# A change to a kernel

A Trainium2 kernel in raw Bass. Each change is traced through the code before it is run; then its result is given, and at the end why.

## The inputs

From the reference program:

~~~python
kernel_name = 'mk_sandwich_d2_jaxref_r8_255d4e'
~~~

The reference program's inputs, by name, type and shape:

~~~text
L0_attn_hidden_states: float32 [2, 1024, 256]
L0_attn_slope_rate: float32 [16, 1, 1]
L0_attn_w_qkv: float32 [6144, 256]
L0_attn_w_gate: float32 [2048, 256]
L0_attn_w_out: float32 [256, 2048]
L0_attn_norm_w: float32 [2048]
L0_ffn_gate_w: float32 [16, 256]
L0_ffn_w_gate_up: float32 [16, 256, 352]
L0_ffn_w_down: float32 [16, 176, 256]
L0_ffn_shared_gate_up: float32 [256, 704]
L0_ffn_shared_down: float32 [352, 256]
L1_attn_Wq: float32 [256, 256]
L1_attn_bq: float32 [256]
L1_attn_Wk: float32 [256, 32]
L1_attn_bk: float32 [32]
L1_attn_Wv: float32 [256, 32]
L1_attn_bv: float32 [32]
L1_attn_Wo: float32 [256, 256]
L1_attn_bo: float32 [256]
L1_ffn_w_gate_up: float32 [2048, 256]
L1_ffn_w_down: float32 [256, 1024]
~~~

## The kernel

This version passes the check below. Parts that the changes do not touch are left out, as marked.

~~~python
import math
import numpy as np
import concourse.bass as bass
from concourse import mybir
from concourse.alu_op_type import AluOpType as ALU
from contextlib import ExitStack
F32 = mybir.dt.float32
F32R = mybir.dt.float32r
BF16, F16 = mybir.dt.bfloat16, mybir.dt.float16
I32 = mybir.dt.int32
ACT = mybir.ActivationFunctionType
AX = mybir.AxisListType
P = 128
BATCH, SEQ, HID = 2, 1024, 256
TOK = BATCH * SEQ
TT = TOK // P
KT = HID // P
SEG = 512
# ... lines 19 to 24 left out
DMA = 16
# ... lines 26 to 34 left out
class Scope:
# ... lines 36 to 53 left out
    def sb(self, name, shape, dt=F32):
        if name in self.row_names:
            first, self.row_used = self.row_used, self.row_used + math.prod(shape[1:])
            part = self.row[:, first:self.row_used]
            if len(shape) == 4:
                part = part.rearrange("p (a b c) -> p a b c", a=shape[1], b=shape[2])
            return part
# ... lines 61 to 118 left out
class Norms:
# ... lines 120 to 233 left out
    def dve_first(self, dve, chain, arrived):
        at = slice(TPS, 2 * TPS)
        for j in range(TPS):
            dve.wait_ge(arrived[j], DMA)
# ... lines 238 to 304 left out
class AttentionOutput:
# ... lines 306 to 332 left out
        at = self.columns(g)
# ... lines 334 to 337 left out
        at = self.columns(g)
# ... lines 339 to 342 left out
        at = self.columns(g)
# ... lines 344 to 347 left out
        at = self.columns(g)
        act.wait_ge(self.spread_ready, g + 1)
        act.activation(self.root[:, at], self.spread[:, at], ACT.Sqrt).then_inc(self.root_ready, 1)
    def pe_turn(self, pe, g, banks):
        pe.wait_ge(self.spread_ready, g + 1)
        for half in range(2):
            for i in range(2):
                for f in range(KT):
                    at = slice((2 * half + i) * P, (2 * half + i + 1) * P)
                    last = pe.transpose(banks[half][:, i * HID + f * P:i * HID + (f + 1) * P], self.keep.acc[:, g, f, at], self.keep.ident[:])
            last.then_inc(self.back, 1)
    def act_take(self, act, g, banks):
        act.wait_ge(self.factor_ready, g + 1)
        for half in range(2):
            act.wait_ge(self.back, 2 * g + half + 1)
            for i in range(2):
                t = g * TPS + 2 * half + i
                last = act.activation(self.y[:, t, :], banks[half][:, i * HID:(i + 1) * HID], ACT.Copy, scale=self.factor[:, t:t + 1])
            last.then_inc(self.y_ready, 1)
def linear_attention(nc, keep, x, slope, w_pairs, wout_pairs, norm_w, output, after):
    with Scope(nc, "lin") as c:
# ... lines 369 to 373 left out
        two = lambda n, dt=F32: c.sb(n, [P, 2, SEG], dt)
# ... lines 375 to 384 left out
        q_mm, k_mm, v_mm, g_mm, t_mm, s_mm, d_mm, o_mm, w_mm = (sem(n + "_mm") for n in "qkvgtsdow")
# ... lines 386 to 400 left out
        def pe_pass(pe, hp, first, last_pass=False):
# ... lines 402 to 424 left out
            for seg in range(SEGS):
# ... lines 426 to 453 left out
                for b in range(2):
# ... lines 455 to 464 left out
                    last.then_inc(v_mm, 1)
# ... lines 466 to 526 left out
        HALVES = (slice(0, 512), slice(512, 1024))
# ... lines 528 to 543 left out
        def act_split(act, hp):
            act.wait_ge(raw_in, DMA * (hp + 1))
            for half in HALVES:
                act.activation(w_hi[:, :, half], raw[:, :, half], ACT.Copy).then_inc(w_hi_done, 1)
# ... lines 548 to 550 left out
        def act_pass(act, hp, first, last):
            for seg in range(SEGS):
# ... lines 553 to 561 left out
                for b in range(2):
                    act.wait_ge(v_mm, 2 * t + 1 + b)
# ... lines 564 to 623 left out
        def dve_split_half(dve, hp, n):
            dve.wait_ge(w_hi_done, 2 * hp + 1 + n)
            half = HALVES[n]
            dve.tensor_tensor(w_lo[:, :, half], raw[:, :, half], w_hi[:, :, half].bitcast(F32), ALU.subtract).then_inc(w_lo_done, 1)
# ... lines 628 to 630 left out
        def accumulate(dve, t, seg):
            for f in range(KT):
                dve.wait_ge(w_mm, 2 * t + 1 + f)
                part = keep.acc[:, seg, f, :]
                dve.tensor_tensor(part, part, bank[4 + f][:], ALU.add).then_inc(acc_sb, 1)
        def dve_pass(dve, hp, first, last, chain, norms_chain=None):
            for seg in range(SEGS):
# ... lines 638 to 658 left out
                if closing:
# ... lines 660 to 663 left out
                    after.dve_late_stats(dve, norms_chain, "y", seg - 1, lambda half: dve.wait_ge(output.y_ready, 2 * seg - 1 + half))
# ... lines 665 to 703 left out
        def pool_pass(pool, hp, first, last=False):
            for seg in range(SEGS):
# ... lines 706 to 712 left out
                part = keep.squares[:, seg * SEG:(seg + 1) * SEG]
                for a in range(2):
# ... lines 715 to 718 left out
                    pool.tensor_tensor(part, part, sq[:, a, :], ALU.add).then_inc(squares_sb, 1)
# ... lines 720 to 814 left out
class Affine:
# ... lines 816 to 821 left out
    def statistics(self, dve, chain, tiles, g, half):
        js = (2 * half, 2 * half + 1)
# ... lines 824 to 848 left out
class AddNorm:
# ... lines 850 to 854 left out
    def statistics(self, dve, chain, g, half):
        self.affine.statistics(dve, chain, self.y[:, g * TPS:(g + 1) * TPS, :], g, half)
# ... lines 857 to 870 left out
        a, at = self.affine, slice(2 * h, 2 * h + 2)
# ... lines 872 to 921 left out
class TurnNorm:
# ... lines 923 to 926 left out
    def statistics(self, dve, chain, g, half):
        self.affine.statistics(dve, chain, self.keep.x[:, g * TPS:(g + 1) * TPS, :], g, half)
# ... lines 929 to 1137 left out
def feed_forward(nc, keep, y, before, turn, fetched, out):
    with Scope(nc, "ffn") as c:
# ... lines 1140 to 1144 left out
        after = AddNorm(c, keep, "after", y, None, keep.last_added)
# ... lines 1146 to 1149 left out
        with nc.Block() as block:
# ... lines 1151 to 1179 left out
            def _(dve):
# ... lines 1181 to 1183 left out
                for half in range(2):
                    before.statistics(dve, chain, 1, half)
# ... lines 1186 to 1295 left out
        self.before, self.every = c.sb("before", [P, P], BF16), c.sb("every", [P, P], BF16)
# ... lines 1297 to 1320 left out
        made, upto, before = self.made, self.upto, self.before
# ... lines 1322 to 1413 left out
        left, one, weight = ((self.score, self.ones[:, 0], self.keep.weight1), (self.rest, self.ones[:, 1], self.keep.weight2))[n]
# ... lines 1415 to 1449 left out
        both = rest.rearrange("p (b t) e -> p b t e", b=1).broadcast_to([P, 2, TT, NE])
# ... lines 1451 to 1642 left out
def experts(nc, keep, expert_down, tokens_x, sorted_y):
    y, output, norms, w_up, w_down, gate_w, expert_up = keep.route
    with Scope(nc, "route") as c:
# ... lines 1646 to 1657 left out
        with nc.Block() as block:
# ... lines 1659 to 1688 left out
            def _(dve):
                chain = Chain(dve, own)
                norms.dve_late_stats(dve, chain, "x", L - 1)
                norms.dve_late_stats(dve, chain, "y", L, lambda half: dve.wait_ge(output.y_ready, 2 * L + half + 1))
# ... lines 1693 to 1788 left out
def moe_keep(keep, c):
# ... lines 1790 to 1795 left out
    keep.arrived = [c.sem(f"arrived{t}") for t in range(TT)]
    keep.xs_in = [c.sem(f"xs_in{b}") for b in range(4)]
    keep.k_moved = [c.sem(f"k_moved{b}") for b in range(BATCH)]
# ... lines 1799 to 1805 left out
WH, WD, WG, WIN = 16, 16, 2, 32
REP = WH // WG
STEP = WIN // 2
USED = SEQ // WIN * STEP + STEP
WPAIRS = SEQ // WIN // 2
GD = WG * WD
RR = REP // 4
class WindowWeights:
    def __init__(self, c):
# ... lines 1815 to 1818 left out
        self.bq, self.bkv = sb("bq", [P, RR]), sb("bkv", [2 * GD, 1])
        self.zero, self.arrived, self.split_hi, self.split_lo = (c.sem(n) for n in ("wkv_zero", "win_arrived", "win_split_hi", "win_split_lo"))
    def sp_load(self, sp, w):
        loads = [(self.wq[:], w["Wq"].rearrange("(k p) n -> p k n", p=P))]
        loads += [(self.wkv[:, :, n * GD:(n + 1) * GD], w[name].rearrange("(k p) n -> p k n", p=P)) for n, name in enumerate(("Wk", "Wv"))]
        loads += [(self.bkv[n * GD:(n + 1) * GD, :], w[name]) for n, name in enumerate(("bk", "bv"))]
# ... lines 1825 to 1828 left out
        for to, source in loads:
            sp.dma_start(to, source).then_inc(self.arrived, DMA)
    def pool_zero(self, pool):
        pool.memset(self.wkv[:], 0.0).then_inc(self.zero, 1)
    def act_high(self, act):
        act.wait_ge(self.arrived, self.loads * DMA)
# ... lines 1835 to 1842 left out
PER_BATCH = TT // BATCH
class GroupNorm:
# ... lines 1845 to 1858 left out
    def part(self, k, i):
# ... lines 1860 to 1876 left out
    def dve_apply(self, dve, k, tiles, done):
        dve.wait_ge(self.affine_ready[k], 1)
        for i in tiles:
            dve.tensor_scalar(self.part(k, i), self.source(k)[:, self.tiles[i], :], self.mean_var[k][:, i, 0:1], self.scale[k][:, i:i + 1],
                              ALU.subtract, ALU.mult).then_inc(done, 1)
    def act_apply(self, act, k, tiles):
        act.wait_ge(self.affine_ready[k], 2)
        for i in tiles:
            act.activation(self.part(k, i), self.source(k)[:, self.tiles[i], :], ACT.Identity,
# ... lines 1886 to 1918 left out
    def dve_x_by_tile(self, dve, chain):
        for i in range(self.n + 1):
            if i < self.n:
                dve.wait_ge(self.z_ready["y"], i + 1)
                xs = self.keep.x[:, self.tiles[i], :]
                dve.tensor_tensor(xs, xs, self.part("y", i), ALU.add).then_inc(self.added, 1)
# ... lines 1925 to 1936 left out
    def pe_turn(self, pe, banks):
        for j in range(TPS):
            self.pe_wait_x(pe, j)
            for k in range(KT):
                last = pe.transpose(banks[k][:, j * P:(j + 1) * P], self.part("x", j)[:, k * P:(k + 1) * P], self.keep.ident[:])
                if j == TPS - 1:
                    last.then_inc(self.turned, 1)
    def pe_turn_tail(self, pe, bank):
        self.pe_wait_x(pe, TPS)
        for k in range(KT):
            last = pe.transpose(bank[:, k * TAIL_ROWS:(k + 1) * TAIL_ROWS], self.part("x", TPS)[0:TAIL_ROWS, k * P:(k + 1) * P],
# ... lines 1948 to 1950 left out
        at, _ = self.columns()
# ... lines 1952 to 1960 left out
        at, _ = self.columns()
# ... lines 1962 to 1965 left out
        at = self.columns()[1]
# ... lines 1967 to 1969 left out
    keep.sorted_y = sorted_y
def window_attention(nc, keep, y, weights, before, turn, fetched, w):
    with Scope(nc, "tail") as c:
        sb = c.sb
        sorted_y = keep.sorted_y
        q3 = sb("q3", [P, RR, WPAIRS, 4, WIN])
        sb("rest_of_split", [P, 256])
        bank = c.banks(8)
        net = Swiglu(nc, c, keep, y, bank, SHARED, SHARED_EARLY, keep.shared)
        net.split_before = True
        oP = sb("oP", [P, BATCH, RR, WPAIRS * 2 * WIN])
        spare = sb("spare", [P, TPS, HID])[:]
        own, pool_own, taken = c.sem("own"), c.sem("pool_own"), c.sem("taken")
        turned = bank[6:8]
        turn.banks = turned
        RING, AHEAD = 8, 3
        got = keep.acc[:].rearrange("p s k t -> p (s k t)").rearrange("p (b r f) -> p b r f", b=2, r=RING)
        z = {"y": [spare, before.z[:, 0:1, :]], "x": [turn.z, before.z[:, 1:2, :]]}
        power, powered, table = sb("power", [P, USED_TILES]), c.sem("powered"), sb("table", [P, 1])
        zero, zero_made = sb("zero", [P, 1]), c.sem("zero_made")
        used = [GroupNorm(c, f"used{b}", keep, y, list(range(b * PER_BATCH, b * PER_BATCH + USED_TILES)), z, True, power, True, (2, 3) if b == 0 else ()) for b in range(BATCH)]
        rest = [GroupNorm(c, f"rest{b}", keep, y, list(range(b * PER_BATCH + USED_TILES, (b + 1) * PER_BATCH)), z, False, power) for b in range(BATCH)]
        ORDER = [t for group in used + rest for t in group.tiles]
        STEPS = [(g, j) for g in range(SHARED_EARLY, SEGS) for j in range(net.J)]
        arrived = keep.arrived
        wq_hi, wq_lo, wkv_hi, wkv_lo = weights.wq_hi, weights.wq_lo, weights.wkv_hi, weights.wkv_lo
        wo, bo, bq, bkv = weights.wo, weights.bo, weights.bq, weights.bkv
        qT = sb("qT", [P, BATCH, RR, USED])
        kvT = keep.squares[0:2 * GD, 0:BATCH * USED].rearrange("p (b t) -> p b t", b=BATCH)
        q2 = sb("q2", [P, REP, WPAIRS * WIN])
        k2 = keep.more.rearrange("p (h g n) -> p h g n", h=2, g=WG)
        VS = 2 * GD + 2 * WG
        v2 = sb("v2", [P, BATCH, WPAIRS, VS])
        vdup = oP[:, 1].rearrange("p r n -> p (r n)").rearrange("p (m h g k) -> p m h g k", m=WPAIRS, h=2, g=WG)
        less, prob = ([a[:, x, :] for x in range(2)] for a in (net.silu, net.h))
        pT, raw_o = [sb(f"pT{x}", [P, SEG])[:] for x in range(2)], [sb(f"raw_o{x}", [P, 4, VS])[:] for x in range(2)]
        most, inv = ([sb(f"{n}{x}", [P, SEG // WIN]) for x in range(2)] for n in ("most", "inv"))
        o = [sb(f"o{x}", [P, 4 * 2 * GD])[:] for x in range(2)]
        k_zero, v_zero, v_one = keep.k_zero, keep.v_zero, keep.v_one
        vdup_sb, oP_sb = (c.sem(n) for n in ("vdup", "oP"))
        q3_sb = [c.sem(f"q3_{n}") for n in range(BATCH * RR)]
        q_mm, kv_mm, v_mm, q_sb, kv_sb, v_sb = (c.sem(n) for n in ("q_mm", "kv_mm", "v_mm", "q_sb", "kv_sb", "v_sb"))
        s_mm, most_sb, less_sb, prob_sb, t_mm, pT_sb, o_mm, raw_o_sb, inv_sb, o_sb, y_mm, y_sb = (
            c.sem(n) for n in ("s_mm", "most", "less", "prob", "t_mm", "pT", "o_mm", "raw_o", "inv", "o", "y_mm", "y_done"))
        k_moved, q_moved = keep.k_moved, [c.sem(f"q_moved{n}") for n in range(BATCH * RR)]
        HALF = USED // 2
        JOBS = [(b, rr, mq) for b in range(BATCH) for mq in range(4) for rr in range(RR)]
        NJ, NB = len(JOBS), len(JOBS) // BATCH
        kv_bank, q_bank, v_bank, tail_bank = (bank[0:2], turned), (bank[2:4], turned), (bank[5], bank[7]), (bank[2], bank[5])
        rows = lambda b, half, n=1: slice(b * 2 * GD + half * GD, b * 2 * GD + (half + n) * GD)
        by_window = lambda a: a.rearrange("p (w k) -> p w k", k=WIN)
        spread_w = lambda a: a.rearrange("p (w o) -> p w o", o=1).broadcast_to([P, SEG // WIN, WIN])
        pair = lambda n: JOBS[n][0] * TT // 4 + JOBS[n][2]
        PARTS = (slice(0, 4), slice(4, WPAIRS))
        def arranged(n, part):
            b, rr = n // RR, n % RR
            return (q3[rows(b, 0, 2), rr, PARTS[part]].rearrange("p m r q -> p r m q"),
                    q2[rows(b, 0, 2), rr * 4:rr * 4 + 4, :].rearrange("p r (m q) -> p r m q", q=WIN)[:, :, PARTS[part], :])
        def move_q(eng, b, rr, rs):
            eng.wait_ge(q_sb, 2 * (b * RR + rr) + 2)
            for r in rs:
                for half in range(2):
                    eng.dma_start(q2[rows(b, half), rr * 4 + r, :],
                                  qT[r * GD:(r + 1) * GD, b, rr, half * STEP:half * STEP + WPAIRS * WIN]).then_inc(q_moved[b * RR + rr], DMA)
        def value_blocks(b):
            for half in range(2):
                for g in range(WG):
                    at = (half * WG + g) * WIN
                    col = half * GD + g * WD
                    yield (v2[at:at + WIN, b, :, col:col + WD],
                           v_bank[b][at:at + WIN, :].rearrange("p (m n) -> p m n", n=GD)[:, :, g * WD:(g + 1) * WD])
        with nc.Block() as block:
            @block.sync
            def _(sp):
                weights.sp_load(sp, w)
                sp.wait_ge(k_zero, 1)
                for b in range(BATCH):
                    sp.wait_ge(kv_sb, 2 * b + 2)
                    for half in range(2):
                        for g in range(WG):
# ... lines 2050 to 2062 stand in the diff
                chain = Chain(pool, pool_own)
                weights.pool_zero(pool)
                for norm in (before, turn):
                    pool.memset(norm.affine.power[:], -0.5).then_inc(norm.affine.powered, 1)
                pool.memset(zero[:], 0.0).then_inc(zero_made, 1)
                pool.memset(power[:], -0.5).then_inc(powered, 1)
                pool.wait_ge(powered, 1)
# ... lines 2070 to 2075 stand in the diff
                        pool.wait_ge(taken, n - RING + 1)
                    if n >= AHEAD:
                        pool.wait_ge(arrived[ORDER[n - AHEAD]], 2 * DMA)
                    for x, slot in enumerate((keep.slot1, keep.slot2)):
                        pool.indirect_dma_start(out=got[:, x, n % RING, :], out_offset=None, in_=sorted_y,
                                                in_offset=bass.IndirectOffsetOnAxis(ap=slot[:, t:t + 1], axis=0)).then_inc(arrived[t], DMA)
                    if n == 5:
                        a.pool_scale(pool, chain, "y")
                    if n == 6:
                        a.pool_scale(pool, chain, "x")
                c0.pool_scale(pool, chain, "y")
                for n in range(NJ):
                    pool.wait_ge(raw_o_sb, n + 1)
                    pool.wait_ge(inv_sb, n + 1)
                    if n >= 2:
                        pool.wait_ge(oP_sb, n - 1)
                    pool.tensor_tensor(o[n % 2].rearrange("p (j i d) -> p j i d", j=4, d=WD), raw_o[n % 2][:, :, 0:2 * GD].rearrange("p j (i d) -> p j i d", d=WD),
                                       inv[n % 2][:].rearrange("p (j i o) -> p j i o", j=4, o=1).broadcast_to([P, 4, 2 * WG, WD]), ALU.mult).then_inc(o_sb, 1)
                    if n == 3:
                        c1.pool_scale(pool, chain, "y")
                    if n == 4:
                        c0.add(pool)
                    if n == 5:
                        a.pool_shift_x(pool)
                    if n == 6:
                        b.pool_shift_x(pool)
                    if n == 8:
                        c1.add(pool)
                    if n == 7:
                        before.affine.scale_and_shift(pool, chain, 0)
                    if n == 11:
                        turn.affine.scale_and_shift(pool, chain, 0)
            @block.vector
            def _(dve):
                chain = Chain(dve, own)
                (a, b), (c0, c1) = used, rest
                def weigh(group, *places):
                    for i in places:
                        t = group.tiles[i]
                        n = ORDER.index(t)
                        if t // TPS >= SHARED_EARLY:
                            dve.wait_ge(net.y_sb, 2 * (t // TPS - SHARED_EARLY + 1))
                        dve.wait_ge(arrived[t], 2 * DMA)
                        chain.link(dve.scalar_tensor_tensor(y[:, t, :], got[:, 0, n % RING, :], keep.weight1[:, t:t + 1], y[:, t, :], ALU.mult, ALU.add))
                        dve.scalar_tensor_tensor(y[:, t, :], got[:, 1, n % RING, :], keep.weight2[:, t:t + 1], y[:, t, :], ALU.mult, ALU.add).then_inc(taken, 1)
                        dve.wait_ge(taken, n + 1)
                        group.dve_stats(dve, chain, "y", i)
                def arrange(n, part):
                    dve.wait_ge(q_moved[n], 8 * DMA)
                    to, source = arranged(n, part)
                    dve.tensor_copy(to, source).then_inc(q3_sb[n], 1)
                weigh(a, 0)
                net.dve_product(dve, *STEPS[0])
                weigh(a, 1, 2)
                net.dve_product(dve, *STEPS[1])
                net.dve_product(dve, *STEPS[2])
                weigh(a, 3, 4)
                a.dve_known(dve, chain, "y")
                net.dve_product(dve, *STEPS[3])
                a.dve_x_scaled(dve, chain)
                net.dve_product(dve, *STEPS[4])
                a.dve_apply(dve, "x", a.by_dve, a.z_dve)
                net.dve_product(dve, *STEPS[5])
                weights.dve_low(dve)
                a.dve_low(dve, turned)
                a.dve_low_tail(dve, tail_bank[0])
                dve.wait_ge(v_zero, 1)
                for i in range(2 * WG):
                    dve.memset(v2[i * WIN:(i + 1) * WIN, :, :, 2 * GD + i:2 * GD + i + 1], 1.0).then_inc(v_one, 1)
                weigh(b, 0, 1)
                weigh(b, 2, 3, 4)
                b.dve_known(dve, chain, "y")
                b.dve_x_scaled(dve, chain)
                for i in range(NJ + 7):
                    if i < NJ:
                        x = i % 2
                        scores = by_window(bank[x][:])
                        dve.wait_ge(s_mm, i + 1)
                        dve.tensor_reduce(most[x][:], scores, AX.X, ALU.max).then_inc(most_sb, 1)
                        dve.wait_ge(most_sb, i + 1)
                        if i >= 2:
                            dve.wait_ge(prob_sb, i - 1)
                        dve.tensor_tensor(by_window(less[x]), scores, spread_w(most[x][:]), ALU.subtract).then_inc(less_sb, 1)
                    if i == NJ - 1:
                        dve.wait_ge(a.shifted, a.n)
                        before.add(dve, 0)
# ... lines 2162 to 2169 stand in the diff
                    if 2 <= i < 5:
                        weigh(c0, i - 2)
                    if i == 4:
                        c0.dve_known(dve, chain, "y")
                    if 5 <= i < 8:
                        weigh(c1, i - 5)
                    if i == 7:
                        c1.dve_known(dve, chain, "y")
                    if 4 <= i < NJ + 4:
                        n = i - 4
                        dve.wait_ge(raw_o_sb, n + 1)
                        if n >= 2:
                            dve.wait_ge(o_sb, n - 1)
                        dve.reciprocal(inv[n % 2][:].rearrange("p (j i) -> p j i", j=4), raw_o[n % 2][:, :, 2 * GD:VS]).then_inc(inv_sb, 1)
                    if 5 <= i < NJ + 5:
                        n = i - 5
                        bb, rr, mq = JOBS[n]
                        dve.wait_ge(o_sb, n + 1)
                        if bb and mq == 0 and rr == 0:
                            dve.wait_ge(v_mm, BATCH)
                        dve.transpose(oP[:, bb, rr, mq * 4 * 2 * WIN:(mq + 1) * 4 * 2 * WIN], o[n % 2]).then_inc(oP_sb, 1)
                    if i == NB - 1:
                        arrange(RR, 0)
                        arrange(RR, 1)
                    if 7 <= i and JOBS[i - 7][1] == RR - 1:
                        t = pair(i - 7)
                        if t % 4 >= 2:
                            dve.wait_ge(rest[t // 4].z_ready["y"], rest[t // 4].n)
                        dve.wait_ge(y_mm, t + 1)
                        dve.tensor_tensor(y[:, 2 * t:2 * t + 2, :], bank[5][:].rearrange("p (a f) -> p a f", a=2),
                                          bo[:].rearrange("p (o f) -> p o f", o=1).broadcast_to([P, 2, HID]), ALU.add).then_inc(y_sb, 1)
                        if t < 2:
                            dve.wait_ge(y_sb, t + 1)
                            before.statistics(dve, chain, 0, t)
                    if i == NJ + 5:
                        turn.dve_low(dve, 0)
            @block.scalar
            def _(act):
                (a, b), (c0, c1) = used, rest
                def take_kv(b):
                    for n in range(2):
                        act.wait_ge(kv_mm, 2 * b + n + 1)
                        act.activation(kvT[:, b, n * HALF:(n + 1) * HALF], kv_bank[b][n][0:2 * GD, 0:HALF], ACT.Identity, bias=bkv[:, 0:1]).then_inc(kv_sb, 1)
                def take_q(b, rr):
                    for n in range(2):
                        i = (b * RR + rr) * 2 + n
                        act.wait_ge(q_mm, i + 1)
# ... lines 2217 to 2224 stand in the diff
                            last = act.activation(vdup[GD:2 * GD, :, half, g, :], v, ACT.Copy)
                    last.then_inc(vdup_sb, 1)
                def values(b):
                    act.wait_ge(v_one, 2 * WG)
                    act.wait_ge(v_mm, b + 1)
                    for to, source in value_blocks(b):
                        last = act.activation(to, source, ACT.Copy)
                    last.then_inc(v_sb, 1)
                def arrange(n, part):
                    act.wait_ge(q_moved[n], 8 * DMA)
                    to, source = arranged(n, part)
                    act.activation(to, source, ACT.Copy).then_inc(q3_sb[n], 1)
                net.act_step(act, *STEPS[0])
                net.act_step(act, *STEPS[1])
                weights.act_high(act)
                net.act_step(act, *STEPS[2])
                act.wait_ge(zero_made, 1)
                act.activation(k2, zero[:, 0:1].rearrange("p (h g n) -> p h g n", h=1, g=1).broadcast_to([P, 2, WG, WPAIRS * WIN]), ACT.Copy).then_inc(k_zero, 1)
                net.act_step(act, *STEPS[3])
                flat_v = v2[:].rearrange("p b m n -> p (b m n)")
                act.activation(flat_v, zero[:, 0:1].broadcast_to([P, BATCH * WPAIRS * VS]), ACT.Copy).then_inc(v_zero, 1)
                net.act_step(act, *STEPS[4])
                net.act_output(act, SHARED_EARLY)
                net.act_step(act, *STEPS[5])
                a.act_apply(act, "x", (0, 1, 4))
                a.act_high(act, turned)
                a.act_high_tail(act, tail_bank[0])
                net.act_output(act, SEGS - 1)
                take_kv(0)
# ... lines 2254 to 2265 stand in the diff
                        b.act_apply(act, "x", range(b.n))
                    if i == 2:
                        b.act_high(act, turned)
                        b.act_high_tail(act, tail_bank[1])
                    if i == 4:
                        take_kv(1)
                    if i in (5, 6):
                        take_q(1, i - 5)
                    if i == 5:
                        duplicate(1)
                    if i == 7:
                        values(1)
                    if i < NJ:
                        act.wait_ge(less_sb, i + 1)
# ... lines 2280 to 2287 stand in the diff
                        if n >= 2:
                            act.wait_ge(o_mm, n - 1)
                        act.activation(pT[n % 2], bank[2 + n % 2][:], ACT.Copy).then_inc(pT_sb, 1)
                    if 3 <= i < NJ + 3:
                        n = i - 3
                        act.wait_ge(o_mm, n + 1)
                        if n >= 2:
                            act.wait_ge(inv_sb, n - 1)
                            act.wait_ge(o_sb, n - 1)
                        act.activation(raw_o[n % 2].rearrange("p j v -> p (j v)"), bank[4][:, 0:4 * VS], ACT.Copy).then_inc(raw_o_sb, 1)
                    if i == 6:
                        c0.act_apply(act, "y", range(c0.n))
                    if i == 10:
                        act.wait_ge(c0.added, c0.adds())
                        c1.act_apply(act, "y", range(c1.n))
                    if i == NB - 1:
                        arrange(RR + 1, 0)
                        arrange(RR + 1, 1)
                    if i == NB + 5:
                        before.act_apply(act, 0)
                    if i == NJ - 1:
                        act.activation(table[:], power[:, 0:1], ACT.Silu)
                    if i == NJ + 1:
                        turn.act_apply(act, 0)
                turn.act_high(act, 0)
            @block.tensor
            def _(pe):
                def project(to, w_hi, w_lo, cols, b, n):
                    toks = slice(b * SEQ + n * HALF, b * SEQ + (n + 1) * HALF)
                    for f in range(KT):
                        last = three_passes(nc, to[:, 0:HALF], (w_hi[:, f, cols], w_lo[:, f, cols]),
                                            (keep.xT_hi[:, f, toks], keep.xT_lo[:, f, toks]), f == 0, f == KT - 1)
                    return last
                def project_kv(b):
                    pe.wait_ge(used[b].high if b == 0 else used[b].low, KT + 1)
                    pe.wait_ge(weights.split_lo, 2)
                    for n in range(2):
                        toks = slice(b * SEQ + n * HALF, b * SEQ + (n + 1) * HALF)
                        to = kv_bank[b][n][:, 0:HALF]
                        for f in range(KT):
                            nc.tensor.matmul(to, wkv_hi[:, f, 0:P], keep.xT_hi[:, f, toks], start=f == 0, stop=False)
                            nc.tensor.matmul(to, wkv_lo[:, f, 0:P], keep.xT_hi[:, f, toks], start=False, stop=False)
                        if b == n == 0:
                            pe.wait_ge(used[b].low, KT + 1)
                        for f in range(KT):
                            last = nc.tensor.matmul(to, wkv_hi[:, f, 0:P], keep.xT_lo[:, f, toks], start=False, stop=f == KT - 1)
                        last.then_inc(kv_mm, 1)
                def project_q(b, rr):
                    for n in range(2):
                        i = (b * RR + rr) * 2 + n
                        if rr:
                            pe.wait_ge(q_sb, i - 1)
                        elif b:
# ... lines 2341 to 2347 stand in the diff
                        last = pe.transpose(v_bank[b][:, m * GD:(m + 1) * GD], vdup[GD:2 * GD, m, :, :, :].rearrange("p h g k -> p (h g k)"),
                                            keep.ident[GD:2 * GD, GD:2 * GD])
                    last.then_inc(v_mm, 1)
                for n, step in enumerate(STEPS):
                    net.pe_up(pe, *step)
                    if n >= 2:
                        net.pe_down(pe, *STEPS[n - 2])
                net.pe_down(pe, *STEPS[-2])
                used[0].pe_turn(pe, turned)
                pe.wait_ge(net.product_sb, len(STEPS) - 1)
                used[0].pe_turn_tail(pe, tail_bank[0])
                net.pe_down(pe, *STEPS[-1])
                project_kv(0)
                for rr in range(RR):
                    project_q(0, rr)
                pe.wait_ge(net.y_sb, 2 * (SEGS - SHARED_EARLY))
                turn_v(0)
                for i in range(NJ + 7):
                    if i < NJ:
                        b, rr, mq = JOBS[i]
                        if i % NB == 0:
                            pe.wait_ge(k_moved[b], 4 * DMA)
                        if mq < 2:
                            pe.wait_ge(q3_sb[b * RR + rr], mq + 1)
                        if i < 2:
                            pe.wait_ge(kv_sb, 2)
                        else:
                            pe.wait_ge(less_sb, i - 1)
                        for j in range(4):
                            at = slice((mq * 4 + j) * WIN, (mq * 4 + j + 1) * WIN)
                            last = pe.matmul(bank[i % 2][:, j * P:(j + 1) * P].rearrange("p (a k) -> p a k", k=WIN), q3[rows(b, 0, 2), rr, mq * 4 + j].rearrange("p r q -> p (r q)"),
                                             k2[rows(b, 0, 2), :, :, at].rearrange("p a g k -> p (a g) k"), start=True, stop=True)
                        last.then_inc(s_mm, 1)
                    if 2 <= i < NJ + 2:
                        n = i - 2
                        pe.wait_ge(prob_sb, n + 1)
                        if n == 0:
                            pe.wait_ge(q_sb, 2 * RR)
                        if n >= 2:
                            pe.wait_ge(pT_sb, n - 1)
                        for j in range(4):
                            last = pe.transpose(bank[2 + n % 2][:, j * P:(j + 1) * P], prob[n % 2][:, j * P:(j + 1) * P], keep.ident[:])
                        last.then_inc(t_mm, 1)
                    if 3 <= i < NJ + 3:
                        n = i - 3
                        b, rr, mq = JOBS[n]
                        pe.wait_ge(pT_sb, n + 1)
                        pe.wait_ge(v_sb, b + 1)
                        if n >= 1:
                            pe.wait_ge(raw_o_sb, n)
                        for j in range(4):
# ... lines 2399 to 2405 stand in the diff
                        used[1].pe_turn_tail(pe, tail_bank[1])
                    if i == 3:
                        project_kv(1)
                    if i in (4, 5):
                        project_q(1, i - 4)
                    if i == 6:
                        turn_v(1)
                    if i == NJ + 5:
                        turn.pe_turn(pe, 0)
                    if 6 <= i < NJ + 6 and JOBS[i - 6][1] == RR - 1:
                        n = i - 6
                        b, t = JOBS[n][0], pair(n)
                        pe.wait_ge(oP_sb, n + 1)
                        if t == 0:
                            pe.wait_ge(used[1].low, KT + 1)
                        else:
                            pe.wait_ge(y_sb, t)
                        for a in range(2):
                            tile = JOBS[n][2] * 2 + a
                            for rr in range(RR):
                                last = pe.matmul(bank[5][:, a * HID:(a + 1) * HID], oP[:, b, rr, tile * P:(tile + 1) * P], wo[:, rr, :],
                                                 start=rr == 0, stop=rr == RR - 1)
                        last.then_inc(y_mm, 1)
def lay_out_window(Wq, bq, Wk, bk, Wv, bv, Wo, bo):
    return {"Wq": Wq, "bq": np.ascontiguousarray(bq.reshape(RR, P).T), "Wk": Wk, "bk": bk.reshape(GD, 1),
            "Wv": Wv, "bv": bv.reshape(GD, 1), "Wo": Wo, "bo": bo}
def build_program(nc, a, out, tokens_x, sorted_y):
    keep = Keep()
    with Scope(nc, "keep") as whole:
        allocate(nc, keep, whole)
        moe_keep(keep, whole)
        y = whole.sb("y", [P, TT, HID])
        with Scope(nc, "linear_out") as c:
            keep.acc, keep.squares = c.sb("acc", [P, SEGS, KT, SEG]), c.sb("squares", [P, TOK])
            output = AttentionOutput(c, keep, y)
            normed = keep.acc[:].rearrange("p s k t -> p (s k t)").rearrange("p (t f) -> p t f", f=HID)
            after = Norms(c, keep, "after", y, None, normed)
            linear_attention(nc, keep, a["x"], a["slope"], a["wp"], a["wop"], a["nw"], output, after)
            with Scope(nc, "window") as c_window:
                window = WindowWeights(c_window)
                with Scope(nc, "shared") as c_shared:
                    keep.shared = SwigluWeights(c_shared, SHARED)
                    with Scope(nc, "experts_up") as c_up:
                        keep.expert_up, keep.expert_up_in = c_up.sb("expert_up", [P, NE, KT, 2 * INNER]), c_up.sem("expert_up_in")
                        close_attention_and_route(nc, keep, y, output, after, a["shared_gate_up"], a["shared_down"], a["gw"], tokens_x, a["wgu"])
                        experts(nc, keep, a["wdn"], tokens_x, sorted_y)
                    combine_and_norm(nc, keep, sorted_y, y, window, a)
                before, turn = AddNorm(c_window, keep, "before", y), TurnNorm(c_window, keep, "turn", c_window.sb("turn_z", [P, TPS, HID])[:])
                fetched = Fetched(c_window, FFN, keep.acc[:].rearrange("p s k t -> p (s k t)"), keep.squares[:])
                window_attention(nc, keep, y, window, before, turn, fetched, a)
                feed_forward(nc, keep, y, before, turn, fetched, out.rearrange("b (t p) f -> p (b t) f", p=P))
def kernel(L0_attn_hidden_states, L0_attn_slope_rate, L0_attn_w_qkv, L0_attn_w_gate, L0_attn_w_out, L0_attn_norm_w,
           L0_ffn_gate_w, L0_ffn_w_gate_up, L0_ffn_w_down, L0_ffn_shared_gate_up, L0_ffn_shared_down,
           L1_attn_Wq, L1_attn_bq, L1_attn_Wk, L1_attn_bk, L1_attn_Wv, L1_attn_bv, L1_attn_Wo, L1_attn_bo,
           L1_ffn_w_gate_up, L1_ffn_w_down):
    import concourse.bacc as bacc
    from concourse.bass_utils import run_bass_kernel_spmd
    arrays = {
        "x": L0_attn_hidden_states, "slope": L0_attn_slope_rate,
        **lay_out_linear(L0_attn_w_qkv, L0_attn_w_gate, L0_attn_w_out, L0_attn_norm_w),
        **lay_out_moe(L0_ffn_gate_w, L0_ffn_w_gate_up, L0_ffn_w_down),
        "shared_gate_up": L0_ffn_shared_gate_up, "shared_down": L0_ffn_shared_down,
        **lay_out_window(L1_attn_Wq, L1_attn_bq, L1_attn_Wk, L1_attn_bk, L1_attn_Wv, L1_attn_bv, L1_attn_Wo, L1_attn_bo),
        "ffn_up": L1_ffn_w_gate_up.T, "ffn_down": L1_ffn_w_down.T,
    }
    arrays = {f"in_{n}": np.ascontiguousarray(v) for n, v in arrays.items()}
    nc = bacc.Bacc("TRN2", target_bir_lowering=False, num_devices=1)
    a = {n[3:]: nc.dram_tensor(n, v.shape, mybir.dt.from_np(v.dtype), kind="ExternalInput").ap() for n, v in arrays.items()}
    out = nc.dram_tensor("out", (BATCH, SEQ, HID), F32, kind="ExternalOutput").ap()
    tokens_x = nc.dram_tensor("tokens_x", (TOK, HID), F32).ap()
    sorted_y = nc.dram_tensor("sorted_y", (SLOTS, HID), F32).ap()
    build_program(nc, a, out, tokens_x, sorted_y)
    return run_bass_kernel_spmd(nc, [arrays], core_ids=[0]).results[0]["out"]
~~~

## The check

Each version is built for the chip and then run in the instruction-level simulator with its race detector on. The run must end, and the outputs must be finite and agree with the reference within bounds. A version can fail by a data race, a semaphore race, a deadlock, NaN or inf, wrong values, a read of memory that it has not written, or a refusal by the build. The simulator fills memory that was never written with NaN and refuses most reads of bytes that still belong to an earlier tile.

## Change 1, to the kernel above

~~~diff
--- before.py
+++ after.py
@@ -2050,13 +2050,13 @@
                             at = b * 2 * GD + half * GD + g * WD
                             sp.dma_start(k2[at:at + WD, half, g, :], kvT[g * WD:(g + 1) * WD, b, half * STEP:half * STEP + WPAIRS * WIN]).then_inc(k_moved[b], DMA)
                     for rr in range(RR):
-                        move_q(sp, b, rr, (0, 1) if b == rr == 0 else range(4))
+                        move_q(sp, b, rr, range(4) if b else (0, 1))
                 sp.wait_ge(taken, TT)
                 for n in range(BATCH * RR):
                     sp.wait_ge(q_moved[n], 8 * DMA)
                 for b in range(BATCH):
                     sp.wait_ge(k_moved[b], 4 * DMA)
-                sp.wait_ge(vdup_sb, BATCH)
+                sp.wait_ge(vdup_sb, 2 * WG + 1)
                 fetched.load(sp, w["ffn_up"], w["ffn_down"])
             @block.gpsimd
             def _(pool):
@@ -2070,6 +2070,11 @@
                 (a, b), (c0, c1) = used, rest
                 for n, t in enumerate(ORDER):
                     if n == BATCH * USED_TILES:
+                        pool.wait_ge(kv_sb, 2)
+                        for half in range(2):
+                            v = kvT[GD:2 * GD, 0, half * STEP:half * STEP + WPAIRS * WIN].rearrange("p (m k) -> p m k", k=WIN)
+                            for g in range(WG):
+                                pool.tensor_copy(vdup[GD:2 * GD, :, half, g, :], v).then_inc(vdup_sb, 1)
                         b.pool_scale(pool, chain, "y")
                         b.pool_scale(pool, chain, "x")
                     if n >= RING:
@@ -2162,8 +2167,6 @@
                         dve.wait_ge(before.added, 1)
                         for half in range(2):
                             turn.statistics(dve, chain, 0, half)
-                    if i == 0:
-                        arrange(0, 1)
                     if i == 2:
                         b.dve_low(dve, turned)
                         b.dve_low_tail(dve, tail_bank[1])
@@ -2217,8 +2220,7 @@
                         act.activation(qT[:, b, rr, n * HALF:(n + 1) * HALF], q_bank[b][n][:, 0:HALF], ACT.Identity, bias=bq[:, rr:rr + 1]).then_inc(q_sb, 1)
                 def duplicate(b):
                     act.wait_ge(kv_sb, 2 * b + 2)
-                    if b:
-                        act.wait_ge(v_mm, b)
+                    act.wait_ge(v_mm, b)
                     for half in range(2):
                         v = kvT[GD:2 * GD, b, half * STEP:half * STEP + WPAIRS * WIN].rearrange("p (m k) -> p m k", k=WIN)
                         for g in range(WG):
@@ -2254,12 +2256,14 @@
                 take_q(0, 0)
                 move_q(act, 0, 0, (2, 3))
                 take_q(0, 1)
-                duplicate(0)
-                arrange(0, 0)
+                move_q(act, 0, 1, (2, 3))
                 act.wait_ge(powered, 1)
                 act.activation(table[:], power[:, 0:1], ACT.Exp)
+                arrange(0, 0)
                 values(0)
-                arrange(1, 0)
+                for part in range(2):
+                    arrange(1, part)
+                arrange(0, 1)
                 for i in range(NJ + 4):
                     if i == 1:
                         act.wait_ge(a.turned, KT + 1)
@@ -2280,8 +2284,6 @@
                         if i >= 2:
                             act.wait_ge(t_mm, i - 1)
                         act.activation(prob[i % 2], less[i % 2], ACT.Exp, scale=float(WD) ** -0.5).then_inc(prob_sb, 1)
-                    if i == 2:
-                        arrange(1, 1)
                     if 2 <= i < NJ + 2:
                         n = i - 2
                         act.wait_ge(t_mm, n + 1)
@@ -2341,7 +2343,7 @@
                             pe.wait_ge(kv_sb, 2 * b + n + 1)
                         project(q_bank[b][n], wq_hi, wq_lo, slice(rr * P, (rr + 1) * P), b, n).then_inc(q_mm, 1)
                 def turn_v(b):
-                    pe.wait_ge(vdup_sb, b + 1)
+                    pe.wait_ge(vdup_sb, 2 * WG + b)
                     if b:
                         pe.wait_ge(q_sb, 2 * BATCH * RR)
                     for m in range(WPAIRS):
@@ -2399,7 +2401,7 @@
                             last = pe.matmul(bank[4][:, j * VS:(j + 1) * VS], pT[n % 2][:, j * P:(j + 1) * P], v2[:, b, mq * 4 + j, :],
                                              start=True, stop=True)
                         last.then_inc(o_mm, 1)
-                    if i == 1:
+                    if i == 2:
                         pe.wait_ge(used[0].low, KT + 1)
                         used[1].pe_turn(pe, turned)
                         pe.wait_ge(v_sb, 1)
~~~

### Trace

1. The diff, hunk by hunk.
 - sync: for b=0 both `rr` rows are moved as `(0, 1)`, for b=1 all four. The final wait becomes `vdup_sb >= 2 * WG + 1`.
 - gpsimd: at `n == BATCH * USED_TILES`, a wait `kv_sb >= 2`, then four copies kvT to vdup, each incrementing `vdup_sb`.
 - vector: `arrange(0, 1)` removed from i=0.
 - scalar `duplicate`: `v_mm >= b` becomes unconditional.
 - scalar prologue: `duplicate(0)` removed; `move_q(act, 0, 1, (2, 3))` added; order is now arrange(0,0), values(0), arrange(1,0), arrange(1,1), arrange(0,1).
 - scalar loop: `arrange(1, 1)` at i=2 removed.
 - tensor `turn_v`: waits `2 * WG + b`.
 - tensor loop: the second used group's turn goes from i=1 to i=2 (banks 6, 7 and 5).

2. Constants: WG=2, WD=16, GD=32, REP=8, RR=2, STEP=16, USED=528, HALF=264, WPAIRS=16, NJ=16, NB=8. `USED_TILES` is defined in left-out lines; 528 tokens span five tiles, and `weigh(a, 3, 4)` agrees, so the pool block runs at n=10.

3. Counts on `q_moved`. Each r has two halves, so two DMAs of 16. Index 0: sync r=0,1 give 64 and scalar r=2,3 give 64, total 128 = `8 * DMA`. Index 1 is now the same split. Indices 2 and 3: sync alone, four r, 128. Every reader waits for the whole 128, so mixing two queues cannot release a reader early. The scalar `move_q(act, 0, 1, ...)` first waits `q_sb >= 4`, reached by the preceding `take_q(0, 1)`; the qT bytes have therefore been written.

4. Are the new pool copies legal? vdup views `oP[:, 1]`, 2*1024 = 2048 elements per partition, matching m16*h2*g2*k32. Destination and source are both [32, 16, 32] on partitions 32 to 63, in SBUF and fp32. The source spans columns half*16 to half*16+512, at most 528. No PSUM is touched, so the Trainium skill's bar on GpSimd and PSUM does not apply. Partitions match between input and output, and no pool copy reads another's output.

5. Do the copies read finished data? kvT for b=0 is written by `take_kv(0)` in two halves, each incrementing `kv_sb`; the pool waits for 2. Scalar increments these itself in order, and b=1 values come later. Closed.

6. Who else touches vdup? `turn_v(0)` waits `vdup_sb >= 4`, all four pool copies. Could scalar's `duplicate(1)` supply one of those four? It waits `v_mm >= 1`, incremented by `turn_v(0)` after its own wait of 4, so the fifth increment follows the four. That same wait orders scalar's overwrite after both the pool writes and PE's reads. `turn_v(1)` waits 5, the full total. DVE's transposes into `oP[:, 1]` wait `v_mm >= BATCH`. No mixed-increment race remains.

7. `fetched.load` uses `keep.squares`, beneath kvT. Sync waits `vdup_sb >= 5`, which covers the pool's four reads and scalar's last copy, and it still waits for `k_moved`. The old value 2 would have been short; the changed one is exact.

8. Does the pool's stop at n=10 close a cycle? Scalar's `take_kv(0)` needs `project_kv(0)`, which needs `used[0].high`, `used[0].low` and the weight splits. On DVE all that lies before `weigh(b, 0, 1)`: it needs ORDER positions 0 to 4 and group a's scales, issued by the pool at n<5, n=5 and n=6. At n=8 and n=9 the pool waits `taken` 1 and 2, group a's tiles. DVE's later `weigh(b, ...)` uses positions 5 to 9, also already issued. `b.pool_scale` comes after the copies, but neither `take_kv(0)` nor anything printed before it uses group b. The hidden GroupNorm bodies are not judged. No cycle in the printed order.

9. Scalar prologue: `values(0)` waits `v_mm >= 1`, hence PE's `turn_v(0)`, hence the four copies, hence `kv_sb` 2, already given by scalar. PE before `turn_v(0)` needs `project_q(0, 0/1)`, taken by scalar earlier, and `net.y_sb`, whose printed outputs precede `take_kv(0)`. `v_one` comes from DVE before group b. This ends with scalar able to reach the loop.

10. `q3_sb`. Index 0 gets part 0 then part 1, both from scalar; index 1 likewise. PE at mq=0 waits 1 and reads m=0..3, part 0. At mq=1 it waits 2 and reads m=4..7 of part 1; mq=2,3 follow on the same queue. Could arrange(0,1) collide with PE's job 0? It writes m=4..15 of rr=0 while job 0 reads m=0..3: disjoint. With DVE's removed call only its `q_moved[0]` wait goes, and scalar's arrange repeats it. Batch 1's arranges at i=7 still wait for indices 2 and 3, sent by sync after `take_q(1, ...)` at scalar i=5,6.

11. The moved turn, with queue order. PE i=2: scores for job 2 wait `less_sb >= 1`; transposes n=0 wait `prob_sb >= 1` and `q_sb >= 4`; then comes the turn. Scalar i=0 gives prob 1 and i=1 gives group b's `act_apply` and prob 2, none needing the turn. Scalar i=2 begins with `b.act_high`, which needs the turn; PE gets there on prob 1 alone. DVE i=2 needs `s_mm` 3, issued by PE before the turn, and `prob_sb >= 1`; then `b.dve_low`. PE i=3 needs less 2, prob 2 and `pT_sb >= 1`; scalar produces the last at i=2 after `act_high` and `t_mm` 1. PE then reaches `project_kv(1)`, which waits `used[1].low`, supplied by DVE i=2. At i=4 scalar takes kv(1). No cycle.

12. Banks for the moved turn. Banks 6 and 7: `used[0].low >= KT + 1` still precedes the writes, and `project_kv(1)` at i=3 waits `used[1].low`. Bank 5: `v_sb >= 1` still stands before the tail, so scalar's `values(0)` reads are finished; bank 5's first output matmul at i=7 waits `used[1].low`. Bank 2 for transposes n=0 keeps `q_sb >= 2 * RR`. PE writes land in issue order by the Trainium skill's page on PSUM, different row tiles apart, and for that pair, `turn_v(0)` and the moved tail in bank 5, PE's `v_sb >= 1` wait stands between them, so the later place adds no PE-against-PE conflict.

13. First-write check: vdup is fully written by the four copies (two halves by two g) before `turn_v(0)` reads it; q3 has, for batch 0, both parts of both rows written by scalar. Values are plain fp32 copies, so the numbers should not shift.

14. Weighing: no printed line leaves a failure. The riskiest new access is the pool's write of vdup beside scalar's `duplicate(1)` and PE's `turn_v(0)`; `pe.wait_ge(vdup_sb, 2 * WG + b)` with `act.wait_ge(v_mm, b)` closes it. The residual risk is in hidden GroupNorm waits around the moved turn. The forecast is a pass.

Verdict before the run: it passes the check (chance of passing: 88 in 100).

### Result

The version failed with a data race.

~~~text
RaceCondition: Serialization hazard (Pool instruction with Q7 core 2 reading SBUF partitions 32-47 then Pool instruction with Q7 core 0 reading SBUF partitions 32-47): the earlier instruction completes at semaphore $111 >= 32 and engine Pool has only waited for $111 >= 0 when the current instruction issues; two Q7 cores both reading, or both writing, the same 16 SBUF partitions at the same time can corrupt data and hang the Pool engine (seen on trn2 hardware). Make the Pool engine wait for the earlier instruction's completion before it issues the current one.
Earlier instruction:
I-8952 :  PL DMACopy out=[dt.float32@linear_out_row_set+3840:[[8192, 128], [1, 256]]] in=[dt.float32@sorted_y_set:[[256, 5120], [1, 256]], dt.int32@keep_slots_set+26:[[32, 128], [1, 1]], R[Pool_last_index_8950]] queue=qPoolDynamic mode=Copy oob_is_err=True cce_op=AluOpType.bypass single_packet=False ant_dge_precooked=False  update:S[keep_arrived10]+=16
Current instruction:
I-8970 :  PL TensorCopy wait:S[tail_kv_sb]>=2 out=[dt.float32@tail_oP_set+133120:[[4096, 32], [128, 16], [1, 32]]] in=[dt.float32@linear_out_row_set+266240:[[8192, 32], [1, 512]]]  update:S[tail_vdup]++1
~~~

## Trying a fix

The earlier instruction is the `slot2` gather of tile 10: `+3840` is 2048 + 7 * 256, so x = 1 and n = 7, and core 2 reads its indices on partitions 32-47. At n = 10 the copies stand before `pool.wait_ge(arrived[ORDER[n - AHEAD]], 2 * DMA)`, so `keep_arrived10` has not been waited for. The current instruction is the added copy. It starts at `GD`, partition 32, and cores count from the operand's start, so core 0 reads 32-47. Of the partitions, step 4 checked only that those of input and output match. A repair must either drain every neighbouring Pool instruction, before and after, or give each core its own partitions. Starting at partition 0 does the latter in both directions, with no drain. The other printed Pool instructions have no slice starting at another partition.

~~~diff
--- before.py
+++ after.py
@@ -2073,7 +2073,7 @@
                         pool.wait_ge(kv_sb, 2)
                         for half in range(2):
-                            v = kvT[GD:2 * GD, 0, half * STEP:half * STEP + WPAIRS * WIN].rearrange("p (m k) -> p m k", k=WIN)
+                            v = kvT[:, 0, half * STEP:half * STEP + WPAIRS * WIN].rearrange("p (m k) -> p m k", k=WIN)
                             for g in range(WG):
-                                pool.tensor_copy(vdup[GD:2 * GD, :, half, g, :], v).then_inc(vdup_sb, 1)
+                                pool.tensor_copy(vdup[0:2 * GD, :, half, g, :], v).then_inc(vdup_sb, 1)
                         b.pool_scale(pool, chain, "y")
                         b.pool_scale(pool, chain, "x")
~~~

Each copy now covers partitions 0-63 from partition 0, so core 2 reads and writes 32-47 just as it does for the gathers. The extra source rows are written by the same `take_kv(0)`, and `sync` reads them and overwrites them only in `fetched.load`, behind its wait `vdup_sb >= 2 * WG + 1`. The extra rows of `oP[:, 1]` have no reader before DVE's transposes, which wait for `v_mm` 2. All counts stay. The remaining risk is a second fault hidden by this one, likely around the moved turn. Chance of passing: 87 in 100.

The patched version passed the check.

The run confirms that copies starting at partition 0 pass beside the outstanding gathers; the patched version was not run on a chip. It cures the fault without a new wait and keeps the copies on Pool, at the price of copying 32 unused rows into `oP[:, 1]`. "must either drain every neighbouring Pool instruction" is too wide: a wait is needed only between a copy and a Pool instruction, before or after it, that could still be running with it and in which another core reads, or writes, the same 16 partitions as the copy's core does. "reads and writes 32-47 just as it does for the gathers" is too wide as well: for a gather core 2 reads the indices there, and the DMA engines write the gathered rows. That the next Pool call, `b.pool_scale`, is safe behind the copies rests on left-out lines, and only the run bears it out.

## Why change 1 failed

The rule comes from the message: two Q7 cores must not both read, or both write, the same 16 SBUF partitions at once, and cores are counted from an operand's start partition. Before the change `duplicate(0)` made these copies on scalar, so no Pool compute instruction started at partition 32 beside the gathers. The fault matters on a chip: the message says corruption or a hang was seen on trn2 hardware.

The trace in hindsight. Step 4 went wrong. It tested shape, memory and dtype and stopped at "Partitions match between input and output, and no pool copy reads another's output". It said nothing of the gathers already issued on the Pool queue, and never asked which Q7 core serves partitions 32 to 63 when an operand starts at 32.

Step 8 came close. It noted that group b's positions 5 to 9 were "also already issued", but used that only for deadlock and never asked whether they had completed. With the `arrived` wait of n=10 below the new block, the gathers of n=7, 8 and 9 may be outstanding there. The Trainium skill's GPSIMD page states that consecutive Pool instructions are no barrier between Q7 cores.

Step 14 thus named the wrong riskiest access: the neighbours on the Pool queue were the risk, not scalar or PE. Its "no printed line leaves a failure" was false as well, and the fault was not in the hidden GroupNorm waits around the moved turn. The patched version passed with that turn left where the change put it.

To carry over. When compute moves onto Pool, work out which Q7 core serves each 16 partitions, in it and in the Pool instructions that may run beside it, counting a compute instruction's cores from its operand's start partition. Then either start the operands so that each core keeps its own partitions, or check that Pool waits for the earlier one's completion between any two instructions, gathers included, in which different cores both read, or both write, the same ones.
